# A change to a kernel

A Trainium2 kernel in Tile. Each change is traced through the code before it is run; then its result is given, and at the end why.

## The inputs

From the reference program:

~~~python
kernel_name = 'mk_adaln_attn_ffn_d1_seqx_r4_f3e687'
~~~

The reference program's inputs, by name, type and shape:

~~~text
x: float32 [4, 512, 512]
fside_BxSxS_0: float32 [4, 512, 512]
cond_512: float32 [4, 128]
L0_cond_w: float32 [512]
L0_cond_u: float32 [512]
L0_attn_Wq: float32 [512, 2048]
L0_attn_Wk: float32 [512, 2048]
L0_attn_Wv: float32 [512, 2048]
L0_attn_Wo: float32 [2048, 512]
L0_attn_betas: float32 [1, 16, 1, 128]
L0_cond2_w: float32 [512]
L0_cond2_u: float32 [512]
L0_ffn_W1: float32 [2048, 512]
L0_ffn_W2: float32 [512, 2048]
L0_ffn_W3: float32 [2048, 512]
~~~

## The kernel

This version passes the check below.

~~~python
import math
from contextlib import ExitStack, nullcontext
import concourse.bass as bass
import concourse.tile as tile
from concourse import mybir
from concourse._compat import with_exitstack
F32 = mybir.dt.float32
FR = mybir.dt.float32r
AF = mybir.ActivationFunctionType
ALU = mybir.AluOpType
AX = mybir.AxisListType
PSUM = bass.MemoryType.PSUM
DRAM = bass.MemoryType.DRAM
P = 128
NB, T, C = 4, 512, 512
NC = C // P
H = 16
NG = H // 2
NS = T // P
HID = 2048
DQ = 32
NH = HID // P
EXP30 = math.exp(30.0)
BIG = 3e38
EXP_LN_SET = 6
NJ = 16
NI = P // NJ
HB = 8
LATER = 150
GH = 2
STEP = 2
@with_exitstack
def tile_block(
    ctx: ExitStack,
    tc: tile.TileContext,
    xT: bass.AP,
    xB: bass.AP,
    fT: bass.AP,
    condT: bass.AP,
    cw: bass.AP,
    betas: bass.AP,
    wqk: bass.AP,
    wv: bass.AP,
    wo: bass.AP,
    w13: bass.AP,
    w2: bass.AP,
    had: bass.AP,
    eyes: bass.AP,
    mask: bass.AP,
    outT: bass.AP,
):
    nc = tc.nc
    V, S, G = nc.vector, nc.scalar, nc.gpsimd
    class Queue:
        fixed, last = False, None
        def put(self, r):
            if self.fixed and self.last is not None:
                tc.add_manual_dep(
                    r.ins,
                    self.last.name,
                    mybir.DependencyInfo(mybir.DependencyClass.NoSync, mybir.DependencyReason.DATA),
                    reason="order of the products",
                )
            self.last = r.ins
            return r
        def matmul(self, *a, **k):
            return self.put(nc.tensor.matmul(*a, **k))
        def transpose(self, *a, **k):
            return self.put(nc.tensor.transpose(*a, **k))
    PE = Queue()
    scale = 1.0 / math.sqrt(P)
    def dma(out, in_):
        return nc.sync.dma_start(out=out, in_=in_)
    class later:
        def __init__(self, n):
            self.n = n
        def __enter__(self):
            self.p = tc.cur_priority
            tc.cur_priority = self.p + self.n
        def __exit__(self, *a):
            tc.cur_priority = self.p
    S.add_instruction(
        mybir.InstLoadActFuncSet(
            name=nc.get_next_instruction_name(), engine=S.engine, ins=[], outs=[], act_func_set_id=EXP_LN_SET
        )
    )
    const = ctx.enter_context(tc.tile_pool(name="const", bufs=1))
    dram = ctx.enter_context(tc.tile_pool(name="park", bufs=1, space=DRAM))
    park2 = dram.tile([NB, P, NC, 2, NS, P // 2], F32, name="park2")
    parka = dram.tile([NB, P, NC, T], F32, name="parka")
    parkx = dram.tile([NB, P, NC, T], F32, name="parkx")
    parky = dram.tile([NB, P, NC, T], F32, name="parky")
    parkw = dram.tile([NH, P, C // DQ, DQ], F32, name="parkw")
    parkh = dram.tile([C // DQ, P, NH, DQ], F32, name="parkh")
    parkb = dram.tile([2, H * P], F32, name="parkb")
    condt = const.tile([P, NB], F32, name="condt")
    dma(condt, condT)
    cws = const.tile([P, 4, NC], F32, name="cws")
    dma(cws, cw)
    eye = const.tile([P, 2, P], F32, name="eye")
    dma(eye, eyes)
    ident, perm = eye[:, 0, :], eye[:, 1, :]
    masks = const.tile([P, P], F32, name="masks")
    dma(masks, mask)
    mz0 = const.tile([P, P + 1], F32, name="mz0")
    V.memset(mz0[:, 0:P], 0.0)
    V.memset(mz0[:, P : P + 1], -1.0 / P)
    def sigmoid(out, in_):
        S.activation(out, in_, AF.Exp, scale=-1.0)
        V.tensor_scalar(out, out, 1.0, None, ALU.add)
        V.reciprocal(out, out)
    tf = const.tile([P, NB], F32, name="tf")
    cb = const.tile([P, NB], F32, name="cb")
    hb = const.tile([P, NB], F32, name="hb")
    dec = const.tile([P, 2, NB, NC], F32, name="dec")
    rest = const.tile([P, 2, NB, NC], F32, name="rest")
    with tc.tile_pool(name="ini", bufs=1) as ini, tc.tile_pool(
        name="inip", bufs=1, space=PSUM
    ) as inip:
        ones = ini.tile([P, P], F32, name="ones")
        V.memset(ones, 1.0)
        ps = inip.tile([P, NB], F32, name="ps_tf")
        PE.matmul(ps, ones, condt, start=True, stop=True)
        sigmoid(tf, ps)
        row = ini.tile([16, P], F32, name="row")
        dma(row, betas)
        sg = ini.tile([16, P], F32, name="sg")
        sigmoid(sg, row)
        ng = ini.tile([16, P], F32, name="ng")
        om = ini.tile([16, P], F32, name="om")
        V.tensor_scalar(ng, sg, -1.0, None, ALU.mult)
        V.tensor_scalar(om, sg, -1.0, 1.0, ALU.mult, ALU.add)
        dma(parkb[0].rearrange("(h v) -> h v", v=P), ng)
        dma(parkb[1].rearrange("(h v) -> h v", v=P), om)
        V.tensor_scalar(cb, tf, -0.2, -0.8, ALU.mult, ALU.add)
        V.tensor_scalar(hb, tf, 0.5, 0.5, ALU.mult, ALU.add)
        ew = ini.tile([P, 2, NC], F32, name="ew")
        S.activation(ew, cws[:, 0:2, :], AF.Exp)
        S.activation(ew, ew, AF.Exp, scale=-1.0)
        for i in range(2):
            for b in range(NB):
                V.tensor_scalar(dec[:, i, b, :], ew[:, i, :], hb[:, b : b + 1], None, ALU.mult)
        lo = ini.tile([P, 2, NB, NC], F32, name="lo")
        V.tensor_scalar(lo, dec, -1.0, 1.0, ALU.mult, ALU.add)
        V.scalar_tensor_tensor(rest, dec, 1.0, lo, ALU.add, ALU.mult)
    def split(hi, lo, src, eng_hi, eng_lo):
        if eng_hi is S:
            S.copy(hi, src)
        else:
            eng_hi.tensor_copy(hi, src)
        eng_lo.tensor_tensor(lo, src, hi.bitcast(F32), ALU.subtract)
    attn = ExitStack()
    apool = attn.enter_context(tc.tile_pool(name="acts", bufs=1))
    cpool = attn.enter_context(tc.tile_pool(name="cond", bufs=1))
    def wkv(pool, b, c, which, done):
        dcol = dec[:, which, b, c : c + 1]
        d_bc = dcol.to_broadcast([P, T])
        kt = pool.tile([P, T], F32, name="kt")
        dma(kt, fT[b, :, c, :])
        e = pool.tile([P, T], F32, name="e")
        S.activation(e, kt, AF.Exp)
        eu = pool.tile([P, T], F32, name="eu")
        mark = S.activation(eu, kt, AF.Exp, bias=cws[:, 2 + which, c : c + 1])
        V.tensor_scalar(e, e, EXP30, None, ALU.min)
        ev = pool.tile([P, T], F32, name="ev")
        G.tensor_tensor(ev, e, kt, ALU.mult)
        last = pool.tile([P, 2], F32, name="last")
        for n, x in enumerate((e, ev)):
            V.tensor_tensor_scan(x, d_bc, x, 0.0, ALU.mult, ALU.add)
            V.tensor_tensor(last[:, n : n + 1], x[:, T - 1 : T], dcol, ALU.mult)
            S.mul(x, x, rest[:, which, b, c : c + 1])
            V.tensor_tensor_scan(x[:, ::-1], d_bc, x[:, ::-1], last[:, n : n + 1], ALU.mult, ALU.add)
        if pool is cpool:
            V.tensor_scalar(eu, eu, EXP30, None, ALU.min)
            G.tensor_tensor(e, e, eu, ALU.add)
            G.tensor_tensor(eu, eu, kt, ALU.mult)
        else:
            V.scalar_tensor_tensor(e, eu, EXP30, e, ALU.min, ALU.add)
            V.scalar_tensor_tensor(eu, eu, EXP30, kt, ALU.min, ALU.mult)
        G.tensor_tensor(ev, ev, eu, ALU.add)
        done(ev, e, eu, kt)
        return mark.ins
    def ratio(num, den, y, b):
        S.activation(y, den, AF.Ln)
        S.activation(y, y, AF.Exp, scale=-1.0)
        G.tensor_tensor(den, den, y, ALU.mult)
        V.scalar_tensor_tensor(y, den, 2.0, y, ALU.subtract, ALU.mult)
        V.scalar_tensor_tensor(num, num, cb[:, b : b + 1], y, ALU.mult, ALU.mult)
    def cond1(pool, b, c, done):
        def fin(num, den, y, kt):
            xt = kt if pool is cpool else pool.tile([P, T], F32, name="xt")
            dma(xt, xT[b, :, c, :])
            S.activation(xt, xt, AF.Exp, scale=-1.0)
            G.tensor_scalar(xt, xt, 1.0, 1.0, ALU.add, ALU.mult)
            V.scalar_tensor_tensor(den, den, 1e-8, xt, ALU.max, ALU.mult)
            V.tensor_scalar(den, den, BIG, None, ALU.min)
            ratio(num, den, y, b)
            done(num)
        return wkv(pool, b, c, 0, fin)
    def cond2_pre(pool, b, c):
        def fin(num, den, y, kt):
            V.tensor_scalar(den, den, 1e-8, BIG, ALU.max, ALU.min)
            ratio(num, den, y, b)
            nv = num.rearrange("p (s half r) -> p s half r", s=NS, half=2)
            for half in range(2):
                dma(park2[b - b % 2 + half, :, c, b % 2], nv[:, :, half, :])
        return wkv(pool, b, c, 1, fin)
    def w2_products(pool, ps_pool, hads, q):
        raw = pool.tile([P, NH, DQ], F32, name="w2raw")
        dma(raw, w2[q])
        ps = ps_pool.tile([P, NH, DQ], F32, name="big")
        nc.tensor.matmul(ps, hads, raw, start=True, stop=True)
        a = pool.tile([P, NH, DQ], F32, name="w2out")
        S.mul(a, ps, 1.0 / math.sqrt(HID))
        dma(parkh[q], a)
    def w2_sums(q):
        a = cpool.tile([P, NH, DQ], F32, name="kt")
        dma(a, parkh[q])
        o = cpool.tile([P, NH, DQ], F32, name="ev")
        for st in range(4):
            s = 1 << st
            av = a.rearrange("p (n two s) d -> p n two (s d)", two=2, s=s)
            ov = o.rearrange("p (n two s) d -> p n two (s d)", two=2, s=s)
            G.tensor_tensor(ov[:, :, 0], av[:, :, 0], av[:, :, 1], ALU.add)
            G.tensor_tensor(ov[:, :, 1], av[:, :, 0], av[:, :, 1], ALU.subtract)
            a, o = o, a
        dma(parkw[:, :, q, :].rearrange("j p d -> p j d"), a)
    wp = attn.enter_context(tc.tile_pool(name="w", bufs=1))
    jp = attn.enter_context(tc.tile_pool(name="job", bufs=2))
    rp = attn.enter_context(tc.tile_pool(name="raw", bufs=1))
    pbig = attn.enter_context(tc.tile_pool(name="pbig", bufs=3, space=PSUM))
    psml = attn.enter_context(tc.tile_pool(name="psml", bufs=1, space=PSUM))
    def load_split(src, name, bufs):
        hi = wp.tile([P, 1024], FR, name=name + "hi", bufs=bufs)
        lo = wp.tile([P, 1024], FR, name=name + "lo", bufs=bufs)
        for i in range(4):
            cols = bass.ts(i, T // 2)
            raw = rp.tile([P, T // 2], F32, name="raw", bufs=4)
            dma(raw, src[:, cols])
            split(hi[:, cols], lo[:, cols], raw, V, G)
        return hi, lo
    def load_group(g):
        ws = {}
        def qk(i):
            w = load_split(wqk[2 * g + i].rearrange("p a c k -> p (a c k)"), "qk", 3)
            ws[f"qk{i}"] = [t.rearrange("p (a c k) -> p a c k", a=2, c=NC) for t in w]
        qk(0)
        w = load_split(wv[g].rearrange("p c k -> p (c k)"), "v", 1)
        ws["v"] = [t.rearrange("p (c k) -> p c k", c=NC) for t in w]
        qk(1)
        for i, n in enumerate(("nbe", "omb")):
            t = wp.tile([P, 2 * P], F32, name=n, bufs=2)
            dma(t, parkb[i : i + 1, 256 * g : 256 * g + 256].to_broadcast([P, 256]))
            ws[n] = t.rearrange("p (h v) -> p h v", h=2)
        return ws
    def three(ps, pairs, first=True, last=True):
        n = 3 * len(pairs)
        i = 0
        for (lh, ll), (rh, rl) in pairs:
            for l, r in ((lh, rh), (lh, rl), (ll, rh)):
                PE.matmul(ps, l, r, start=first and i == 0, stop=last and i == n - 1)
                i += 1
    def values(ws, ahi, alo, out):
        vt = jp.tile([P, NS, 2, P + 1], F32, name="vt")
        vs = jp.tile([P, NS, 2, P], F32, name="vs")
        out += [vt, vs]
        G.memset(vt[:, :, :, P : P + 1], -1.0)
        whi, wlo = ws["v"]
        for tp in range(NS // 2):
            ps = pbig.tile([P, 2, 2, P], F32, name="big")
            for i in range(2):
                tsl = bass.ts(2 * tp + i, P)
                for c in range(NC):
                    three(
                        ps[:, i].rearrange("p h v -> p (h v)"),
                        [((ahi[:, c, tsl], alo[:, c, tsl]), (whi[:, c, :], wlo[:, c, :]))],
                        first=c == 0,
                        last=c == NC - 1,
                    )
                    if (i, c) in ((0, 2), (1, 1)):
                        yield
            S.copy(vt[:, 2 * tp : 2 * tp + 2, :, 0:P], ps)
            G.tensor_tensor(
                vs[:, 2 * tp : 2 * tp + 2],
                vt[:, 2 * tp : 2 * tp + 2, :, 0:P],
                ws["omb"][:, None, :, :].to_broadcast([P, 2, 2, P]),
                ALU.mult,
            )
            yield
    def project(ws, i, which, ahi, alo, out):
        whi, wlo = ws[f"qk{i}"]
        ps = pbig.tile([P, T], F32, name="big")
        for c in range(NC):
            for n, (l, r) in enumerate(((whi, ahi), (whi, alo), (wlo, ahi))):
                k = 3 * c + n
                PE.matmul(ps, l[:, which, c, :], r[:, c, :], start=k == 0, stop=k == 3 * NC - 1)
                if k in (3, 7):
                    yield
        full = jp.tile([P, T], F32, name="qk"[which] + "T")
        S.copy(full, ps)
        part = slice(P, T) if which == 0 else slice(0, T - P)
        sg = jp.tile([P, T - P], F32, name="qk"[which] + "s", bufs=3)
        S.activation(sg, full[:, part], AF.Exp)
        V.tensor_scalar(sg, sg, 1.0, None, ALU.min)
        V.scalar_tensor_tensor(sg, full[:, part], 1.0, sg, ALU.add, ALU.max)
        out += [full, sg.rearrange("p (s t) -> p s t", t=P)]
        yield
    def attend(ws, i, vt, vs, kT, ks, qT, qs, ohi, olo):
        yield
        sc = psml.tile([P, NS, P], F32, name="sc")
        for s in range(NS):
            PE.matmul(sc[:, s, :], qT[:, bass.ts(s, P)], kT[:, bass.ts(s, P)], start=True, stop=True)
        pr = jp.tile([P, NS, P], F32, name="pr")
        V.tensor_tensor(pr, sc, masks[:, None, :].to_broadcast([P, NS, P]), ALU.add)
        mx = jp.tile([P, NS], F32, name="mx")
        V.reduce_max(mx, pr, axis=AX.X)
        V.tensor_scalar(mx, mx, -scale, None, ALU.mult)
        sm = jp.tile([P, NS], F32, name="sm")
        for s in range(NS):
            S.activation(
                pr[:, s, :], pr[:, s, :], AF.Exp, bias=mx[:, s : s + 1], scale=scale, accum_out=sm[:, s : s + 1]
            )
        V.reciprocal(sm, sm)
        V.tensor_tensor(pr, pr, sm[:, :, None].to_broadcast([P, NS, P]), ALU.mult)
        kn_ps = psml.tile([P, NS - 1, P], F32, name="tr")
        for s in range(NS - 1):
            PE.transpose(kn_ps[:, s, :], ks[:, s, :], ident)
        kn = jp.tile([P, NS - 1, P], F32, name="kn")
        S.copy(kn, kn_ps)
        yield
        mem = mz0
        ams = []
        for s in range(NS):
            if s > 0:
                n = 2 if s < NS - 1 else 1
                qk_ps = psml.tile([P, 2, P + 1], F32, name="qk")
                if n == 2:
                    PE.matmul(qk_ps[:, 1, :], ks[:, s, :], mem, start=True, stop=True)
                PE.matmul(qk_ps[:, 0, :], qs[:, s - 1, :], mem, start=True, stop=True)
                rd = jp.tile([P, 2], F32, name="rd")
                V.reciprocal(rd[:, 0:n], qk_ps[:, 0:n, P])
                if n == 2:
                    V.scalar_tensor_tensor(
                        vt[:, s, i, 0:P], qk_ps[:, 1, 0:P], rd[:, 1:2], vt[:, s, i, 0:P], ALU.mult, ALU.add
                    )
                am = jp.tile([P, P], F32, name="am", bufs=6)
                V.scalar_tensor_tensor(am, qk_ps[:, 0, 0:P], rd[:, 0:1], ws["nbe"][:, i, :], ALU.mult, ALU.mult)
                ams.append(am)
                yield
            if s < NS - 1:
                up = psml.tile([P, P + 1], F32, name="up")
                PE.matmul(up, kn[:, s, :], vt[:, s, i, :], start=True, stop=True)
                new = jp.tile([P, P + 1], F32, name="mem", bufs=3)
                V.tensor_tensor(new, up, mem, ALU.add)
                mem = new
                yield
            if s == 1:
                pt_ps = psml.tile([P, NS, P], F32, name="tr")
                for t in range(NS):
                    PE.matmul(pt_ps[:, t, :], pr[:, t, :], perm, is_transpose=True, start=True, stop=True)
                pt = jp.tile([P, NS, P], F32, name="pt", bufs=1)
                S.copy(pt, pt_ps)
        yield "out"
        at = psml.tile([P, NS, P], F32, name="at")
        for s in range(NS):
            PE.matmul(at[:, s, :], vs[:, s, i, :], pt[:, s, :], start=True, stop=s == 0)
            if s > 0:
                PE.matmul(at[:, s, :], ams[s - 1], perm, is_transpose=True, start=False, stop=True)
        av = at.rearrange("p s (j i) -> p j s i", j=NJ)
        S.copy(ohi, av)
        V.tensor_tensor(olo, av, ohi.bitcast(F32), ALU.subtract)
    def project_out(k, ohi, olo, lo=0, n=T):
        cols = slice(lo, lo + n)
        for c in range(NC):
            ps = pbig.tile([P, n], F32, name="big")
            for jq in range(4):
                raw = op.tile([P, 4, P], F32, name="wor", bufs=3)
                dma(raw, wo[c, jq])
                whi = op.tile([P, 4, P], FR, name="wohi", bufs=2)
                wlo = op.tile([P, 4, P], FR, name="wolo", bufs=2)
                split(whi, wlo, raw, V, V)
                for i in range(4):
                    j = 4 * jq + i
                    three(
                        ps,
                        [((whi[:, i, :], wlo[:, i, :]), (ohi[:, j, cols], olo[:, j, cols]))],
                        first=j == 0,
                        last=j == NJ - 1,
                    )
                    if n == T or i % 2:
                        yield
            for m in range(lo, lo + n, T // 2):
                part = slice(m, m + T // 2)
                xc = rp.tile([P, T // 2], F32, name="raw", bufs=4)
                dma(xc, xB[k, :, c, part])
                V.tensor_tensor(xc, xc, ps[:, m - lo : m - lo + T // 2], ALU.add)
                dma(parkx[k, :, c, part], xc)
                sg = rp.tile([P, T // 2], F32, name="raw", bufs=4)
                S.activation(sg, xc, AF.Exp, scale=-1.0)
                S.activation(sg, sg, AF.Ln, bias=1.0)
                gate = S.activation(sg, sg, AF.Exp, scale=-1.0)
                b2 = rp.tile([P, T // 2], F32, name="raw", bufs=4)
                dma(b2, park2[k, :, c].rearrange("p b s r -> p (b s r)")[:, part])
                V.tensor_tensor(b2, b2, sg, ALU.mult)
                sent = dma(parky[k, :, c, part], b2)
        return gate.ins, sent.ins
    def act_tiles():
        return (
            apool.tile([P, NC, T], FR, name="hi", bufs=2),
            apool.tile([P, NC, T], FR, name="lo", bufs=2),
        )
    acts = {}
    ws = load_group(0)
    with tc.tile_pool(name="start1", bufs=1) as s1, tc.tile_pool(name="start0", bufs=3) as s0, tc.tile_pool(
        name="startw", bufs=4
    ) as sw:
        for b in range(2):
            hi, lo = acts[b] = act_tiles()
            for c in range(NC):
                pool = (cpool, s1)[c % 2] if b else s0
                with tc.issue_after(mark) if b else nullcontext():
                    m = cond1(pool, b, c, lambda a: split(hi[:, c, :], lo[:, c, :], a, S, V))
                mark = mark if b else m
        with later(LATER):
            hads = sw.tile([P, P], F32, name="hads", bufs=1)
            dma(hads, had)
            for q in range(C // DQ):
                w2_products(sw, pbig, hads, q)
    op = attn.enter_context(tc.tile_pool(name="wo", bufs=1, reuse_waits="tile"))
    opool = attn.enter_context(tc.tile_pool(name="heads", bufs=1, reuse_waits="tile"))
    conds = [lambda b=b, c=c: cond2_pre(cpool, b, c) for b in range(2) for c in range(NC)]
    conds += [
        lambda b=b, c=c: cond1(cpool, b, c, lambda a: dma(parka[b, :, c, :], a)) for b in range(2, NB) for c in range(NC)
    ]
    conds += [lambda b=b, c=c: cond2_pre(cpool, b, c) for b in range(2, NB) for c in range(NC)]
    pend = []
    for q in range(C // DQ):
        pend += conds[:1] + [lambda q=q: w2_sums(q)] + conds[1:2]
        conds = conds[2:]
    chains = []
    def advance(stop=None):
        for ch in list(chains):
            ch["wait"] -= 1
            if ch["wait"] > 0 or (ch["part"][0] == stop and ch["at"] == "out"):
                continue
            try:
                ch["at"] = next(ch["gen"])
                ch["wait"] = STEP
            except StopIteration:
                chains.remove(ch)
    def run(gen, stop=None):
        for _ in gen:
            advance(stop)
    def flat(t):
        return t.rearrange("p j b s h i -> p j (b s h i)")
    waiting = None
    PE.fixed = True
    for pair in range(2):
        for half in range(2):
            k = 2 * pair + half
            ohi = opool.tile([P, NJ, 2, NS, HB, NI], FR, name="ohi")
            olo = opool.tile([P, NJ, 2, NS, HB, NI], FR, name="olo")
            for gg in range(HB // 2):
                g = half * HB // 2 + gg
                for n in range(2):
                    ahi, alo = acts[2 * pair + n]
                    if n == 1 and (pair, g) != (1, NG - 1):
                        nxt = load_group((g + 1) % NG)
                    v = []
                    run(values(ws, ahi, alo, v))
                    for i in range(2):
                        qk = []
                        run(project(ws, i, 1, ahi, alo, qk))
                        run(project(ws, i, 0, ahi, alo, qk))
                        o = (slice(None), slice(None), n, slice(None), 2 * gg + i, slice(None))
                        chains.append(dict(gen=attend(ws, i, *v, *qk, ohi[o], olo[o]), wait=STEP, at=None, part=(k, n)))
                        if pend:
                            with later(LATER):
                                pend.pop(0)()
                    if waiting:
                        while any(ch["part"][0] < k for ch in chains):
                            advance(k)
                        run(project_out(*waiting), k)
                        waiting = None
                    if pair == 0 and g == NG - 1:
                        hi, lo = acts[2 + n] = act_tiles()
                        for c in range(NC):
                            for cols in (slice(0, T // 2), slice(T // 2, T)):
                                a = rp.tile([P, T // 2], F32, name="raw", bufs=4)
                                dma(a, parka[2 + n, :, c, cols])
                                split(hi[:, c, cols], lo[:, c, cols], a, V, G)
                ws = nxt
            waiting = (k, flat(ohi), flat(olo))
    while any(ch["part"] == (3, 0) for ch in chains):
        advance()
    run(project_out(*waiting, 0, T // 2))
    while chains:
        advance()
    before = tc.cur_priority
    rest_of = project_out(*waiting, T // 2, T // 2)
    while True:
        try:
            next(rest_of)
        except StopIteration as e:
            gate, sent = e.value
            break
    PE.fixed = False
    attn.close()
    fp = ctx.enter_context(tc.tile_pool(name="ffn", bufs=2, reuse_waits="tile"))
    wf = ctx.enter_context(tc.tile_pool(name="wf", bufs=1, reuse_waits="tile"))
    xf = {
        n: ctx.enter_context(tc.tile_pool(name=n, bufs=1, reuse_waits="tile"))
        for n in ("a0", "a1", "y0", "a2", "a3", "y1", "y2", "y3")
    }
    po = ctx.enter_context(tc.tile_pool(name="po", bufs=4, space=PSUM, reuse_waits="tile"))
    pg = ctx.enter_context(tc.tile_pool(name="pg", bufs=2, space=PSUM, reuse_waits="tile"))
    pl = ctx.enter_context(tc.tile_pool(name="pl", bufs=2, space=PSUM, reuse_waits="tile"))
    x1, acts = {}, {}
    def block(b):
        hi = xf[f"a{b}"].tile([P, NC, T], FR, name="hi")
        lo = xf[f"a{b}"].tile([P, NC, T], FR, name="lo")
        x1[b] = xf[f"y{b}"].tile([P, NC, T], F32, name="y")
        for c in range(NC):
            b2 = fp.tile([P, T], F32, name="b2")
            dma(b2, parky[b, :, c, :])
            split(hi[:, c, :], lo[:, c, :], b2, V, G)
        acts[b] = (hi, lo)
    def ffn_weights(hc):
        raw = wf.tile([P, 2, NC, P], F32, name="raw13", bufs=2)
        dma(raw, w13[hc])
        h13 = wf.tile([P, 2, NC, P], FR, name="w13hi", bufs=4)
        l13 = wf.tile([P, 2, NC, P], FR, name="w13lo", bufs=4)
        split(h13, l13, raw, V, G)
        raw = wf.tile([P, NC, P], F32, name="raw2", bufs=2)
        dma(raw.rearrange("p q d -> p (q d)"), parkw[hc].rearrange("p q d -> p (q d)"))
        h2 = wf.tile([P, NC, P], FR, name="w2hi", bufs=4)
        l2 = wf.tile([P, NC, P], FR, name="w2lo", bufs=4)
        split(h2, l2, raw, V, G)
        return (h13, l13), (h2, l2)
    after = tc.cur_priority
    tc.cur_priority = before
    block(0)
    nxt = [ffn_weights(hc) for hc in range(GH)]
    block(1)
    block(2)
    tc.cur_priority = max(after, tc.cur_priority)
    block(3)
    with tc.issue_after(sent):
        for b in range(NB):
            dma(x1[b], parkx[b])
    for g in range(NH // GH):
        w13s, w2s = zip(*nxt)
        if g < NH // GH - 1:
            nxt = [ffn_weights((g + 1) * GH + k) for k in range(GH)]
        for b in range(NB):
            ahi, alo = acts[b]
            hid = []
            for k in range(GH):
                whi, wlo = w13s[k]
                gp = pg.tile([P, T], F32, name="gp")
                three(gp, [((whi[:, 0, c, :], wlo[:, 0, c, :]), (ahi[:, c, :], alo[:, c, :])) for c in range(NC)])
                lp = pl.tile([P, T], F32, name="lp")
                three(lp, [((whi[:, 1, c, :], wlo[:, 1, c, :]), (ahi[:, c, :], alo[:, c, :])) for c in range(NC)])
                gs = fp.tile([P, T], F32, name="gs")
                with tc.issue_after(gate) if g == 0 else nullcontext():
                    S.activation(gs, gp, AF.Silu)
                V.tensor_tensor(gs, gs, lp, ALU.mult)
                hi = fp.tile([P, T], FR, name="hhi", bufs=4)
                lo = fp.tile([P, T], FR, name="hlo", bufs=4)
                split(hi, lo, gs, S, G)
                hid.append((hi, lo))
            for c in range(NC):
                op = po.tile([P, T], F32, name="op")
                three(op, [((w2s[k][0][:, c, :], w2s[k][1][:, c, :]), hid[k]) for k in range(GH)])
                V.tensor_tensor(x1[b][:, c, :], x1[b][:, c, :], op, ALU.add)
                if g == NH // GH - 1:
                    dma(outT[b, :, c, :], x1[b][:, c, :])
def kernel(**inputs):
    import numpy as np
    import concourse.bacc as bacc
    from concourse.bass_utils import run_bass_kernel_spmd
    a = {k: np.asarray(v) for k, v in inputs.items()}
    def chan(x):
        return x.transpose(0, 2, 1).reshape(NB, NC, P, T).transpose(0, 2, 1, 3)
    def blocked(x):
        x = x.reshape(2, 2, P, NC, NS, 2, P // 2)
        return x.transpose(0, 5, 2, 3, 1, 4, 6).reshape(NB, P, NC, T)
    def unblocked(y):
        y = y.reshape(2, 2, P, NC, 2, NS, P // 2)
        return y.transpose(0, 4, 2, 3, 5, 1, 6).reshape(NB, P, NC, T)
    def per_head(w):
        return w.reshape(NC, P, H, P).transpose(2, 1, 0, 3)
    def rows(w):
        return w.reshape(NH, P, NC, P).transpose(0, 3, 2, 1)
    hh = np.array([[1.0]], np.float32)
    for _ in range(7):
        hh = np.block([[hh, hh], [hh, -hh]])
    eye = np.eye(P, dtype=np.float32)
    tri = np.where(np.tril(np.ones((P, P), bool)), 0.0, -1e30).astype(np.float32)
    cols = [a[n].reshape(NC, P).T for n in ("L0_cond_w", "L0_cond2_w", "L0_cond_u", "L0_cond2_u")]
    arrays = {
        "xT": chan(a["x"]),
        "xB": blocked(chan(a["x"])),
        "fT": chan(a["fside_BxSxS_0"]),
        "condT": a["cond_512"].T,
        "cw": np.stack(cols, axis=1),
        "betas": a["L0_attn_betas"].reshape(H, P),
        "wqk": np.stack([per_head(a["L0_attn_Wq"]), per_head(a["L0_attn_Wk"])], axis=2),
        "wv": a["L0_attn_Wv"].reshape(NC, P, NG, 2 * P).transpose(2, 1, 0, 3),
        "wo": a["L0_attn_Wo"].reshape(4, 4, P, NC, P).transpose(3, 0, 2, 1, 4),
        "w13": np.stack([rows(a["L0_ffn_W1"]), rows(a["L0_ffn_W3"])], axis=2),
        "w2": a["L0_ffn_W2"].reshape(C // DQ, DQ, NH, P).transpose(0, 3, 2, 1),
        "had": hh,
        "eyes": np.stack([eye, eye[:, np.arange(P).reshape(NI, NJ).T.reshape(-1)]], axis=1),
        "mask": tri,
    }
    arrays = {k: np.ascontiguousarray(v) for k, v in arrays.items()}
    nc = bacc.Bacc("TRN2", target_bir_lowering=False, num_devices=1)
    args = {
        k: nc.dram_tensor(k, v.shape, mybir.dt.from_np(v.dtype), kind="ExternalInput").ap() for k, v in arrays.items()
    }
    args["outT"] = nc.dram_tensor("outT", (NB, P, NC, T), F32, kind="ExternalOutput").ap()
    with tile.TileContext(nc, schedule_with_timeline_sim=True) as tc:
        tile_block(tc, **args)
    r = run_bass_kernel_spmd(nc, [arrays], core_ids=[0])
    got = unblocked(np.asarray(r.results[0]["outT"]))
    return np.ascontiguousarray(got.transpose(0, 3, 2, 1).reshape(NB, T, C))
~~~

## The check

Each version is built for the chip and then run in the instruction-level simulator with its race detector on. The run must end, and the outputs must be finite and agree with the reference within bounds. A version can fail by a data race, a semaphore race, a deadlock, NaN or inf, wrong values, a read of memory that it has not written, or a refusal by the build. The simulator fills memory that was never written with NaN and refuses most reads of bytes that still belong to an earlier tile. Tile gives a tile its slot at its first write; tiles of one tag take their slots in the order in which the code first writes them, while other ready work may be reordered; a deadlock over slots is found when the kernel is built.

## Change 1, to the kernel above

~~~diff
--- before.py
+++ after.py
@@ -98,10 +98,8 @@
     cws = const.tile([P, 4, NC], F32, name="cws")
     dma(cws, cw)
     eye = const.tile([P, 2, P], F32, name="eye")
-    dma(eye, eyes)
     ident, perm = eye[:, 0, :], eye[:, 1, :]
     masks = const.tile([P, P], F32, name="masks")
-    dma(masks, mask)
     mz0 = const.tile([P, P + 1], F32, name="mz0")
     V.memset(mz0[:, 0:P], 0.0)
     V.memset(mz0[:, P : P + 1], -1.0 / P)
@@ -122,16 +120,6 @@
         ps = inip.tile([P, NB], F32, name="ps_tf")
         PE.matmul(ps, ones, condt, start=True, stop=True)
         sigmoid(tf, ps)
-        row = ini.tile([16, P], F32, name="row")
-        dma(row, betas)
-        sg = ini.tile([16, P], F32, name="sg")
-        sigmoid(sg, row)
-        ng = ini.tile([16, P], F32, name="ng")
-        om = ini.tile([16, P], F32, name="om")
-        V.tensor_scalar(ng, sg, -1.0, None, ALU.mult)
-        V.tensor_scalar(om, sg, -1.0, 1.0, ALU.mult, ALU.add)
-        dma(parkb[0].rearrange("(h v) -> h v", v=P), ng)
-        dma(parkb[1].rearrange("(h v) -> h v", v=P), om)
         V.tensor_scalar(cb, tf, -0.2, -0.8, ALU.mult, ALU.add)
         V.tensor_scalar(hb, tf, 0.5, 0.5, ALU.mult, ALU.add)
         ew = ini.tile([P, 2, NC], F32, name="ew")
@@ -151,7 +139,7 @@
         eng_lo.tensor_tensor(lo, src, hi.bitcast(F32), ALU.subtract)
     attn = ExitStack()
     apool = attn.enter_context(tc.tile_pool(name="acts", bufs=1))
-    cpool = attn.enter_context(tc.tile_pool(name="cond", bufs=1))
+    cpool = None
     def wkv(pool, b, c, which, done):
         dcol = dec[:, which, b, c : c + 1]
         d_bc = dcol.to_broadcast([P, T])
@@ -160,7 +148,7 @@
         e = pool.tile([P, T], F32, name="e")
         S.activation(e, kt, AF.Exp)
         eu = pool.tile([P, T], F32, name="eu")
-        mark = S.activation(eu, kt, AF.Exp, bias=cws[:, 2 + which, c : c + 1])
+        S.activation(eu, kt, AF.Exp, bias=cws[:, 2 + which, c : c + 1])
         V.tensor_scalar(e, e, EXP30, None, ALU.min)
         ev = pool.tile([P, T], F32, name="ev")
         G.tensor_tensor(ev, e, kt, ALU.mult)
@@ -171,12 +159,12 @@
             S.mul(x, x, rest[:, which, b, c : c + 1])
             V.tensor_tensor_scan(x[:, ::-1], d_bc, x[:, ::-1], last[:, n : n + 1], ALU.mult, ALU.add)
         if pool is cpool:
-            V.tensor_scalar(eu, eu, EXP30, None, ALU.min)
+            mark = V.tensor_scalar(eu, eu, EXP30, None, ALU.min)
             G.tensor_tensor(e, e, eu, ALU.add)
             G.tensor_tensor(eu, eu, kt, ALU.mult)
         else:
             V.scalar_tensor_tensor(e, eu, EXP30, e, ALU.min, ALU.add)
-            V.scalar_tensor_tensor(eu, eu, EXP30, kt, ALU.min, ALU.mult)
+            mark = V.scalar_tensor_tensor(eu, eu, EXP30, kt, ALU.min, ALU.mult)
         G.tensor_tensor(ev, ev, eu, ALU.add)
         done(ev, e, eu, kt)
         return mark.ins
@@ -228,26 +216,26 @@
     wp = attn.enter_context(tc.tile_pool(name="w", bufs=1))
     jp = attn.enter_context(tc.tile_pool(name="job", bufs=2))
     rp = attn.enter_context(tc.tile_pool(name="raw", bufs=1))
-    pbig = attn.enter_context(tc.tile_pool(name="pbig", bufs=3, space=PSUM))
-    psml = attn.enter_context(tc.tile_pool(name="psml", bufs=1, space=PSUM))
-    def load_split(src, name, bufs):
-        hi = wp.tile([P, 1024], FR, name=name + "hi", bufs=bufs)
-        lo = wp.tile([P, 1024], FR, name=name + "lo", bufs=bufs)
+    def load_split(src, name, pool, bufs, eng):
+        hi = pool.tile([P, 1024], FR, name=name + "hi", bufs=bufs)
+        lo = pool.tile([P, 1024], FR, name=name + "lo", bufs=bufs)
         for i in range(4):
             cols = bass.ts(i, T // 2)
             raw = rp.tile([P, T // 2], F32, name="raw", bufs=4)
             dma(raw, src[:, cols])
-            split(hi[:, cols], lo[:, cols], raw, V, G)
+            split(hi[:, cols], lo[:, cols], raw, eng, G)
         return hi, lo
-    def load_group(g):
+    def load_group(g, eng=V, extra=None):
         ws = {}
-        def qk(i):
-            w = load_split(wqk[2 * g + i].rearrange("p a c k -> p (a c k)"), "qk", 3)
+        def more(bufs):
+            return (extra, 1) if extra else (wp, bufs)
+        def qk(i, pool, bufs):
+            w = load_split(wqk[2 * g + i].rearrange("p a c k -> p (a c k)"), "qk", pool, bufs, eng)
             ws[f"qk{i}"] = [t.rearrange("p (a c k) -> p a c k", a=2, c=NC) for t in w]
-        qk(0)
-        w = load_split(wv[g].rearrange("p c k -> p (c k)"), "v", 1)
+        qk(0, wp, 3)
+        w = load_split(wv[g].rearrange("p c k -> p (c k)"), "v", *more(1), eng)
         ws["v"] = [t.rearrange("p (c k) -> p c k", c=NC) for t in w]
-        qk(1)
+        qk(1, *more(3))
         for i, n in enumerate(("nbe", "omb")):
             t = wp.tile([P, 2 * P], F32, name=n, bufs=2)
             dma(t, parkb[i : i + 1, 256 * g : 256 * g + 256].to_broadcast([P, 256]))
@@ -260,11 +248,58 @@
             for l, r in ((lh, rh), (lh, rl), (ll, rh)):
                 PE.matmul(ps, l, r, start=first and i == 0, stop=last and i == n - 1)
                 i += 1
-    def values(ws, ahi, alo, out):
+    def value_tiles(out):
         vt = jp.tile([P, NS, 2, P + 1], F32, name="vt")
         vs = jp.tile([P, NS, 2, P], F32, name="vs")
         out += [vt, vs]
         G.memset(vt[:, :, :, P : P + 1], -1.0)
+        return vt, vs
+    def keep_values(ws, tp, ps, vt, vs):
+        S.copy(vt[:, 2 * tp : 2 * tp + 2, :, 0:P], ps)
+        G.tensor_tensor(
+            vs[:, 2 * tp : 2 * tp + 2],
+            vt[:, 2 * tp : 2 * tp + 2, :, 0:P],
+            ws["omb"][:, None, :, :].to_broadcast([P, 2, 2, P]),
+            ALU.mult,
+        )
+    def keep_projection(which, ps, out):
+        full = jp.tile([P, T], F32, name="qk"[which] + "T")
+        S.copy(full, ps)
+        part = slice(P, T) if which == 0 else slice(0, T - P)
+        sg = jp.tile([P, T - P], F32, name="qk"[which] + "s", bufs=3)
+        S.activation(sg, full[:, part], AF.Exp)
+        V.tensor_scalar(sg, sg, 1.0, None, ALU.min)
+        V.scalar_tensor_tensor(sg, full[:, part], 1.0, sg, ALU.add, ALU.max)
+        out += [full, sg.rearrange("p (s t) -> p s t", t=P)]
+    def first_job(pool, ws, ahi, alo, v, qk):
+        vp = [pool.tile([P, 2, 2, P], F32, name=f"v{tp}") for tp in range(NS // 2)]
+        qp = [[pool.tile([P, T], F32, name=f"qk{i}{which}") for which in range(2)] for i in range(2)]
+        for c in range(NC):
+            for tp in range(NS // 2):
+                for i in range(2):
+                    tsl = bass.ts(2 * tp + i, P)
+                    three(
+                        vp[tp][:, i].rearrange("p h v -> p (h v)"),
+                        [((ahi[:, c, tsl], alo[:, c, tsl]), [w[:, c, :] for w in ws["v"]])],
+                        first=c == i == 0,
+                        last=c == NC - 1 and i == 1,
+                    )
+            for i in range(2):
+                for which in (1, 0):
+                    three(
+                        qp[i][which],
+                        [([w[:, which, c, :] for w in ws[f"qk{i}"]], (ahi[:, c, :], alo[:, c, :]))],
+                        first=c == 0,
+                        last=c == NC - 1,
+                    )
+        vt, vs = value_tiles(v)
+        for i in range(2):
+            for which in (1, 0):
+                keep_projection(which, qp[i][which], qk[i])
+        for tp in range(NS // 2):
+            keep_values(ws, tp, vp[tp], vt, vs)
+    def values(ws, ahi, alo, out):
+        vt, vs = value_tiles(out)
         whi, wlo = ws["v"]
         for tp in range(NS // 2):
             ps = pbig.tile([P, 2, 2, P], F32, name="big")
@@ -279,13 +314,7 @@
                     )
                     if (i, c) in ((0, 2), (1, 1)):
                         yield
-            S.copy(vt[:, 2 * tp : 2 * tp + 2, :, 0:P], ps)
-            G.tensor_tensor(
-                vs[:, 2 * tp : 2 * tp + 2],
-                vt[:, 2 * tp : 2 * tp + 2, :, 0:P],
-                ws["omb"][:, None, :, :].to_broadcast([P, 2, 2, P]),
-                ALU.mult,
-            )
+            keep_values(ws, tp, ps, vt, vs)
             yield
     def project(ws, i, which, ahi, alo, out):
         whi, wlo = ws[f"qk{i}"]
@@ -296,14 +325,7 @@
                 PE.matmul(ps, l[:, which, c, :], r[:, c, :], start=k == 0, stop=k == 3 * NC - 1)
                 if k in (3, 7):
                     yield
-        full = jp.tile([P, T], F32, name="qk"[which] + "T")
-        S.copy(full, ps)
-        part = slice(P, T) if which == 0 else slice(0, T - P)
-        sg = jp.tile([P, T - P], F32, name="qk"[which] + "s", bufs=3)
-        S.activation(sg, full[:, part], AF.Exp)
-        V.tensor_scalar(sg, sg, 1.0, None, ALU.min)
-        V.scalar_tensor_tensor(sg, full[:, part], 1.0, sg, ALU.add, ALU.max)
-        out += [full, sg.rearrange("p (s t) -> p s t", t=P)]
+        keep_projection(which, ps, out)
         yield
     def attend(ws, i, vt, vs, kT, ks, qT, qs, ohi, olo):
         yield
@@ -410,23 +432,47 @@
             apool.tile([P, NC, T], FR, name="lo", bufs=2),
         )
     acts = {}
-    ws = load_group(0)
-    with tc.tile_pool(name="start1", bufs=1) as s1, tc.tile_pool(name="start0", bufs=3) as s0, tc.tile_pool(
-        name="startw", bufs=4
-    ) as sw:
+    with (
+        tc.tile_pool(name="startx", bufs=1) as sx,
+        tc.tile_pool(name="start0", bufs=4) as s0,
+        tc.tile_pool(name="startw", bufs=3) as sw,
+        tc.tile_pool(name="w2p", bufs=2, space=PSUM) as w2p,
+        tc.tile_pool(name="first", bufs=1, space=PSUM) as fps,
+    ):
+        def betas_and_masks():
+            dma(eye, eyes)
+            dma(masks, mask)
+            row = sw.tile([16, P], F32, name="row", bufs=1)
+            dma(row, betas)
+            sg = sw.tile([16, P], F32, name="sg", bufs=1)
+            sigmoid(sg, row)
+            ng = sw.tile([16, P], F32, name="ng", bufs=1)
+            om = sw.tile([16, P], F32, name="om", bufs=1)
+            V.tensor_scalar(ng, sg, -1.0, None, ALU.mult)
+            V.tensor_scalar(om, sg, -1.0, 1.0, ALU.mult, ALU.add)
+            dma(parkb[0].rearrange("(h v) -> h v", v=P), ng)
+            dma(parkb[1].rearrange("(h v) -> h v", v=P), om)
         for b in range(2):
             hi, lo = acts[b] = act_tiles()
             for c in range(NC):
-                pool = (cpool, s1)[c % 2] if b else s0
                 with tc.issue_after(mark) if b else nullcontext():
-                    m = cond1(pool, b, c, lambda a: split(hi[:, c, :], lo[:, c, :], a, S, V))
+                    m = cond1(s0, b, c, lambda a: split(hi[:, c, :], lo[:, c, :], a, S, V if b else G))
                 mark = mark if b else m
-        with later(LATER):
-            hads = sw.tile([P, P], F32, name="hads", bufs=1)
-            dma(hads, had)
-            for q in range(C // DQ):
-                w2_products(sw, pbig, hads, q)
+            if b == 0:
+                betas_and_masks()
+                weights = {0: load_group(0, S)}
+                v1, qk1 = [], [[], []]
+                first_job(fps, weights[0], hi, lo, v1, qk1)
+                with later(LATER):
+                    hads = sw.tile([P, P], F32, name="hads", bufs=1)
+                    dma(hads, had)
+                    for q in range(C // DQ):
+                        w2_products(sw, w2p, hads, q)
+                weights[1] = load_group(1, S, sx)
+    pbig = attn.enter_context(tc.tile_pool(name="pbig", bufs=3, space=PSUM, reuse_waits="tile"))
+    psml = attn.enter_context(tc.tile_pool(name="psml", bufs=1, space=PSUM, reuse_waits="tile"))
     op = attn.enter_context(tc.tile_pool(name="wo", bufs=1, reuse_waits="tile"))
+    cpool = attn.enter_context(tc.tile_pool(name="cond", bufs=1))
     opool = attn.enter_context(tc.tile_pool(name="heads", bufs=1, reuse_waits="tile"))
     conds = [lambda b=b, c=c: cond2_pre(cpool, b, c) for b in range(2) for c in range(NC)]
     conds += [
@@ -460,36 +506,42 @@
             k = 2 * pair + half
             ohi = opool.tile([P, NJ, 2, NS, HB, NI], FR, name="ohi")
             olo = opool.tile([P, NJ, 2, NS, HB, NI], FR, name="olo")
-            for gg in range(HB // 2):
+            jobs = [(gg, n) for gg in range(HB // 2) for n in range(2)]
+            if k == 0:
+                jobs[1:3] = jobs[2:0:-1]
+            for gg, n in jobs:
                 g = half * HB // 2 + gg
-                for n in range(2):
-                    ahi, alo = acts[2 * pair + n]
-                    if n == 1 and (pair, g) != (1, NG - 1):
-                        nxt = load_group((g + 1) % NG)
-                    v = []
+                ahi, alo = acts[2 * pair + n]
+                if n == 1 and (pair, g) != (1, NG - 1) and (g + 1) % NG not in weights:
+                    weights[(g + 1) % NG] = load_group((g + 1) % NG)
+                ws = weights[g] if n == 0 else weights.pop(g)
+                ready = k == gg == n == 0
+                v = v1 if ready else []
+                if not ready:
                     run(values(ws, ahi, alo, v))
-                    for i in range(2):
-                        qk = []
+                for i in range(2):
+                    qk = qk1[i] if ready else []
+                    if not ready:
                         run(project(ws, i, 1, ahi, alo, qk))
                         run(project(ws, i, 0, ahi, alo, qk))
-                        o = (slice(None), slice(None), n, slice(None), 2 * gg + i, slice(None))
-                        chains.append(dict(gen=attend(ws, i, *v, *qk, ohi[o], olo[o]), wait=STEP, at=None, part=(k, n)))
-                        if pend:
-                            with later(LATER):
-                                pend.pop(0)()
-                    if waiting:
-                        while any(ch["part"][0] < k for ch in chains):
-                            advance(k)
-                        run(project_out(*waiting), k)
-                        waiting = None
-                    if pair == 0 and g == NG - 1:
-                        hi, lo = acts[2 + n] = act_tiles()
-                        for c in range(NC):
-                            for cols in (slice(0, T // 2), slice(T // 2, T)):
-                                a = rp.tile([P, T // 2], F32, name="raw", bufs=4)
-                                dma(a, parka[2 + n, :, c, cols])
-                                split(hi[:, c, cols], lo[:, c, cols], a, V, G)
-                ws = nxt
+                    o = (slice(None), slice(None), n, slice(None), 2 * gg + i, slice(None))
+                    gen = attend(ws, i, *v, *qk, ohi[o], olo[o])
+                    chains.append(dict(gen=gen, wait=STEP + 6 * (ready and i), at=None, part=(k, n)))
+                    if pend and (k > 0 or gg > 1 or n > gg == 1):
+                        with later(LATER):
+                            pend.pop(0)()
+                if waiting:
+                    while any(ch["part"][0] < k for ch in chains):
+                        advance(k)
+                    run(project_out(*waiting), k)
+                    waiting = None
+                if pair == 0 and g == NG - 1:
+                    hi, lo = acts[2 + n] = act_tiles()
+                    for c in range(NC):
+                        for cols in (slice(0, T // 2), slice(T // 2, T)):
+                            a = rp.tile([P, T // 2], F32, name="raw", bufs=4)
+                            dma(a, parka[2 + n, :, c, cols])
+                            split(hi[:, c, cols], lo[:, c, cols], a, V, G)
             waiting = (k, flat(ohi), flat(olo))
     while any(ch["part"] == (3, 0) for ch in chains):
         advance()
~~~

### Trace

1. The diff, hunk by hunk.
 - The `eye`, `masks` and betas loads move from the top into `betas_and_masks()`; tiles `row`, `sg`, `ng`, `om` move to pool `startw`.
 - `cpool = None` at first; the pool `cond` is now opened after `op`.
 - `mark` in `wkv` becomes the VectorE instruction on `eu`.
 - `pbig` and `psml` open later; `load_split` and `load_group` take a pool and an engine.
 - `value_tiles`, `keep_values` and `keep_projection` are split out; `first_job` is new, with six PSUM tiles.
 - The start section now has pools `startx`, `start0` (4), `startw` (3), `w2p` (2 PSUM) and `first` (PSUM); `weights[0]` and `weights[1]` are loaded there.
 - The job loop has a new order for k = 0, a dictionary `weights`, a `ready` first job, and a new condition on `pend.pop(0)()`.

2. Moved constants. `eye` and `masks` are first read in `attend` (`ident`, `masks`, `perm`), which is run from the main loop. `betas_and_masks()` runs when b == 0 ends, before that. `parkb` is written there, and the first reads are in `load_group(0, S)` on the next line. Writers come first under the same names.

3. `cpool = None`. In the start section `pool is cpool` compares `s0` with `None`, so the `else` branches are taken: `xt` gets its own tile and `mark` is the `scalar_tensor_tensor`. Both branches set `mark`. By the first `pend` call `cpool` is the real pool, since the lambdas look it up when called.

4. PSUM. `inip` is closed. `first` holds v0, v1 and four `qk` tiles of 2 KiB: 6 banks. `w2p` has tag `big` with 2 slots: 8 in total. After these close, `pbig` takes 3 and `psml` takes sc, tr, qk, up, at: 8 again. It fits both times.

5. `first_job` accumulation. Does the second half of `vp[tp]` lose its sums? For c = 0, i = 0, `first=c == i == 0` is true, so the first product clears the bits of the whole bank; the Trainium skill's PSUM page says the zero region is the whole 2 KiB bank on the quadrants written. For i = 1, c = 0 no start is given, bits of columns 256..511 are clear, so that product overwrites and later ones add. No later start falls in the bank. The four `qk` tiles have own banks and one start each. The sums are right, and `last` on i = 1 only does nothing to the data.

6. `sx` tiles read after their pool closes. `weights[1]` keeps v and one qk pair there: 4 × 4 KiB = 16 KiB. `op` (3×2 + 2×2 + 2×2 = 14 KiB) and `cond` may come to lie on that space. Tile's release of a tile depends on all of its accessors, and `op` is first written in `project_out` during k = 1, after `weights[1]` is last used at (1, 1). `cond` is first written by a popped entry; the pops start only after that job's projections (counted next). How the builder treats a read after the pool's close is not in the printed lines.

7. Job order for k = 0. `jobs[2:0:-1]` is [(1,0), (0,1)], so the order is (0,0), (1,0), (0,1), (1,1), (2,0), (2,1), (3,0), (3,1). At (0,1), `weights` already has key 1; `weights.pop(0)` comes there and `weights.pop(1)` at (1,1), which first loads group 2. (0,0) uses `v1`, `qk1`. Names resolve.

8. The pops. The condition is `if pend and (k > 0 or gg > 1 or n > gg == 1)`. The last term chains to n > gg and gg == 1, so it needs n > 1. But n is 0 or 1, so the term is never true. Pops happen at k = 0 only for gg 2 and 3: 4 jobs, 2 each, 8 pops. (1,1) makes none.

9. What must be popped before which read? `pend` is built as cond, sum, cond for each q. Conds 0..7 are `cond2_pre` for b = 0, 1; cond 6 is entry 9, the sum of q = 3 is entry 10, cond 7 is entry 11. Cond 7 is b = 1, c = 3. So all of `park2[0]` and `park2[1]` needs 12 pops.

10. Who reads it first? After k = 0 `waiting` is set. In job (0,0) of k = 1, two pops are made (total 8 + 2 = 10, entries 0..9), then `if waiting:` runs `project_out(*waiting)` to its end with k = 0. `run` only calls `advance`, which steps chains and pops nothing. In `project_out`, c = 3, the second `part` (256..511, which is b % 2 == 1) does `dma(b2, park2[k, :, c].rearrange(...)[:, part])`, that is, `park2[0, :, 3, 1]`.

11. The only writer of those bytes is `dma(park2[b - b % 2 + half, :, c, b % 2], nv[:, :, half, :])` for b = 1, c = 3: entry 11, popped in the next job, (0,1) of k = 1. In traced order the read precedes the write, so no dependency can put the write first; Tile would even hold the write behind the read. The DRAM tile still has its fill of NaN there. If the read were allowed through, it would go into `V.tensor_tensor(b2, b2, sg, ALU.mult)`, then `parky[0]`, and on into the FFN. Every schedule meets it.

12. The same count for `parka`: b = 2 needs entries up to 17, 18 pops; at (3,0) of k = 1 the total is 8 + 14 = 22. b = 3 needs 24; at (3,1) the total is 8 + 16 = 24, popped before the load. That closes exactly. For k = 2, `park2[2]` needs entries up to 35, 36 pops; `project_out` for k = 2 runs in the first job of k = 3, when the total is 24 + 16 + 2 = 42, past all 40. `parkw` is complete before the FFN.

13. Weighing. The start section, PSUM banks and accumulations hold. The read of `park2[0, :, 3, 1]` two pops too early is certain and independent of schedule. The forecast is a read of DRAM that nothing has written yet, with NaN as its effect if it were allowed through; the read comes first.

Verdict before the run: it reads memory that it has not written, or goes out of bounds (chance of passing: 4 in 100).

### Result

The version produced NaN or inf.

~~~text
NonfiniteError: park2_61 has 32768 nan elements, 100%
~~~

## Trying a fix

Steps 8 to 11 found it. The 32768 NaN elements of `park2_61` are one 128 × 256 read of `park2[0, :, 3, 1]`, 100% unwritten: ten pops, twelve needed. The repair supplies two at k = 0, job (1, 1), after its projections, which `n > gg == 1` never admits.

~~~diff
--- before.py
+++ after.py
@@ -528,5 +528,6 @@
                     gen = attend(ws, i, *v, *qk, ohi[o], olo[o])
                     chains.append(dict(gen=gen, wait=STEP + 6 * (ready and i), at=None, part=(k, n)))
-                    if pend and (k > 0 or gg > 1 or n > gg == 1):
+                    pops = 1 if k > 0 or gg > 1 else 2 * i * n * gg
+                    for _ in range(min(pops, len(pend))):
                         with later(LATER):
                             pend.pop(0)()
~~~

Job (1, 1) now pops two entries at i = 1, so k = 0 makes ten and job (0, 0) of k = 1 reaches twelve before `project_out`. Later counts only grow. The first write into `cond` moves earlier, but stays behind the last traced products on the `startx` weights, so an overlap of the two needs no later reader. Tile sizes are unchanged. A second fault in the parts that the run had not reached remains possible. Chance of passing: 86 in 100.

The patched version passed the check.

The run bears out the pop count and passes the check; the patched version was not run on a chip. It cures the fault by tracing the writer ahead of its reader. It gives up the spacing of one entry per projection in job (1, 1), where both now follow the second, and the count has no entry to spare. Two extra pops in job (0, 0) of k = 1, before `project_out`, would also mend it.

## Why change 1 failed

A dependency follows traced order, so a write traced after a read of the same DRAM bytes cannot supply that read. The rule follows from Tile, which records its dependencies as the code is traced. In the first passing kernel a plain `if pend:` popped an entry after every head's projections, 16 during k = 0, so the writer was traced well ahead. A chip would be harmed: stale DRAM would enter `parky` and the FFN.

The trace in hindsight. The forecast was right about the cause; steps 8 to 11 decided it. Step 13 and the verdict are off in how it shows: they put a report of an unwritten read first, while the check reported NaN in the `park2` data. Step 9 gives the pattern of `pend` too widely: cond, sum, cond holds for q = 0 to 11, and the last four q add a sum alone, since the 24 conds are used up; its count of 12 pops stands. The counts of step 12 hold for the failing version, and the patched version adds two to each total until the 40 entries are used up. Step 6 left open the handling of reads after the pool `startx` closes; the patched version keeps those reads and passes in the simulator. No second fault showed.

To carry over. When deferred work is popped from a list under a new job condition, evaluate the condition for every loop value and count the pops made before each reader of the buffers which that work fills.
